# Early loading of ScalarE activation tables at phase boundaries through a shared warm-up helper

A Trainium2 kernel in raw Bass, reviewed for correctness before it was run.

## The reference

~~~python
import numpy as np
import jax
import jax.numpy as jnp
def _softmax(x, axis=-1):
    return jax.nn.softmax(x, axis=axis)
def _gelu(x):
    return jax.nn.gelu(x, approximate=True)
def _silu(x):
    return jax.nn.silu(x)
def _sigmoid(x):
    return jax.nn.sigmoid(x)
def _layernorm(x, axis=-1, eps=1e-05):
    m = jnp.mean(x, axis=axis, keepdims=True)
    v = jnp.var(x, axis=axis, keepdims=True)
    return (x - m) / jnp.sqrt(v + eps)
def _scatter_add(tgt, idx, src, axis=0):
    return tgt.at[idx].add(src)
def _segment_sum(src, seg, n):
    return jax.ops.segment_sum(src, seg, n)
kernel_name = 'mk_decoder_preln_d1_seqx_r4_8d13db'
def setup_inputs(seed: int=0):
    np.random.seed(seed)
    _w = jnp.asarray
    def _rec_inputs():
        import jax
        import jax.numpy as jnp
        _rk = jax.random.key(seed)
        x = -0.0002928 + 1 * jax.random.normal(jax.random.fold_in(_rk, 1), (1, 2048, 256), jnp.float32)
        _lenS = 2048 - jax.random.randint(jax.random.fold_in(_rk, 7), (1,), 0, max(1, 2048 // 4) + 1, jnp.int32)
        _lenS2 = 1601 - jax.random.randint(jax.random.fold_in(_rk, 8), (1,), 0, max(1, 1601 // 4) + 1, jnp.int32)
        _ctx_1024P = jax.random.normal(jax.random.fold_in(_rk, 11), (1, 16, 256), jnp.float32)
        _ctx_1024c = jax.random.dirichlet(jax.random.fold_in(_rk, 511), 0.3 * jnp.ones((16,), jnp.float32), (1, 1601))
        _ctx_1024t = jnp.einsum('bsk,bkd->bsd', _ctx_1024c, _ctx_1024P)
        _ctx_1024t = _ctx_1024t * jax.lax.rsqrt(jnp.mean(jnp.square(_ctx_1024t)) + 1e-12) * 0.953939
        ctx_1024 = -1.39393e-06 + 0.999914 * (_ctx_1024t + 0.3 * jax.random.normal(jax.random.fold_in(_rk, 611), (1, 1601, 256), jnp.float32))
        _validS = jnp.arange(2048)[None, :] < _lenS[:, None]
        _validS2 = jnp.arange(1601)[None, :] < _lenS2[:, None]
        _causal = jnp.tril(jnp.ones((2048, 2048), dtype=bool))
        mask_BxS2_ik0 = jnp.where(jnp.broadcast_to(_validS2[:, :], (1, 1601)), 0, 1).astype(jnp.int32)
        return (x, ctx_1024, mask_BxS2_ik0)
    x, ctx_1024, mask_BxS2_ik0 = _rec_inputs()
    def _L0_attn_setup():
        import jax, jax.numpy as jnp
        import numpy as np
        def _rope_tables(T, d):
            half = d // 2
            i = jnp.arange(half, dtype=jnp.float32)
            theta = 10000.0 ** (-2.0 * i / d)
            m = jnp.arange(T, dtype=jnp.float32)[:, None]
            ang = m * theta[None, :]
            return (jnp.cos(ang), jnp.sin(ang))
        def _rotate(v, cos, sin):
            B, T, d = v.shape
            half = d // 2
            v2 = v.reshape(B, T, half, 2)
            even, odd = (v2[..., 0], v2[..., 1])
            c = cos[None, :, :]
            s = sin[None, :, :]
            new_even = even * c - odd * s
            new_odd = even * s + odd * c
            return jnp.stack([new_even, new_odd], axis=-1).reshape(B, T, d)
        key = jax.random.key(seed)
        k1, k2, k3, k4 = jax.random.split(key, 4)
        B, T, d = (4, 512, 256)
        x = jax.random.normal(k1, (B, T, d), dtype=jnp.float32)
        scale = 0.02
        Wq = jax.random.normal(k2, (d, d), dtype=jnp.float32) * scale
        Wk = jax.random.normal(k3, (d, d), dtype=jnp.float32) * scale
        Wv = jax.random.normal(k4, (d, d), dtype=jnp.float32) * scale
        return {'x': x, 'Wq': Wq, 'Wk': Wk, 'Wv': Wv}
    _L0_attn_all = _L0_attn_setup()
    _L0_attn_in = {k: v for k, v in _L0_attn_all.items() if k in ('Wq', 'Wk', 'Wv')}
    del _L0_attn_all
    def _L0_xattn_setup():
        import jax, jax.numpy as jnp
        import numpy as np
        B, SQ, SKV, D, H = (2, 512, 512, 256, 16)
        W = D // H
        def _heads(x):
            b, s, _ = x.shape
            return x.reshape(b, s, H, W).transpose(0, 2, 1, 3)
        key = jax.random.key(seed)
        ks = jax.random.split(key, 10)
        s = 1.0 / np.sqrt(D)
        return {'x_q': jax.random.normal(ks[0], (B, SQ, D), jnp.float32), 'x_k': jax.random.normal(ks[1], (B, SKV, D), jnp.float32), 'x_v': jax.random.normal(ks[2], (B, SKV, D), jnp.float32), 'mask': jax.random.randint(ks[3], (B, SKV), 0, 2, jnp.int32), 'Wq': jax.random.normal(ks[4], (D, D), jnp.float32) * s, 'bq': jnp.zeros((D,), jnp.float32), 'Wk': jax.random.normal(ks[5], (D, D), jnp.float32) * s, 'bk': jnp.zeros((D,), jnp.float32), 'Wv': jax.random.normal(ks[6], (D, D), jnp.float32) * s, 'bv': jnp.zeros((D,), jnp.float32)}
    _L0_xattn_all = _L0_xattn_setup()
    _L0_xattn_in = {k: v for k, v in _L0_xattn_all.items() if k in ('Wq', 'bq', 'Wk', 'bk', 'Wv', 'bv')}
    del _L0_xattn_all
    def _L0_ffn_setup():
        import jax, jax.numpy as jnp
        import numpy as np
        B, S, D_MODEL, D_HIDDEN = (4, 512, 256, 1024)
        def act_quant(x):
            scale = 127.0 / jnp.clip(jnp.max(jnp.abs(x), axis=-1, keepdims=True), 1e-05)
            return jnp.clip(jnp.round(x * scale), -128, 127) / scale
        def weight_quant(w):
            scale = 1.0 / jnp.clip(jnp.mean(jnp.abs(w)), 1e-05)
            return jnp.clip(jnp.round(w * scale), -1, 1) / scale
        def bit_linear(x, w):
            xq = x + jax.lax.stop_gradient(act_quant(x) - x)
            wq = w + jax.lax.stop_gradient(weight_quant(w) - w)
            return jnp.einsum('bsd,hd->bsh', xq, wq)
        def depthwise_conv1d(x_bcl, w, b):
            y = jax.lax.conv_general_dilated(x_bcl, w, window_strides=(1,), padding=[(1, 1)], dimension_numbers=('NCH', 'OIH', 'NCH'), feature_group_count=x_bcl.shape[1])
            return y + b[None, :, None]
        key = jax.random.key(seed)
        ks = jax.random.split(key, 5)
        lim1 = 1.0 / np.sqrt(D_MODEL)
        lim2 = 1.0 / np.sqrt(D_HIDDEN)
        limc = 1.0 / np.sqrt(3.0)
        return {'x': jax.random.normal(ks[0], (B, S, D_MODEL), dtype=jnp.float32), 'w1': jax.random.uniform(ks[1], (D_HIDDEN, D_MODEL), jnp.float32, -lim1, lim1), 'conv_w': jax.random.uniform(ks[2], (D_HIDDEN, 1, 3), jnp.float32, -limc, limc), 'conv_b': jax.random.uniform(ks[3], (D_HIDDEN,), jnp.float32, -limc, limc), 'w2': jax.random.uniform(ks[4], (D_MODEL, D_HIDDEN), jnp.float32, -lim2, lim2)}
    _L0_ffn_all = _L0_ffn_setup()
    _L0_ffn_in = {k: v for k, v in _L0_ffn_all.items() if k in ('w1', 'conv_w', 'conv_b', 'w2')}
    del _L0_ffn_all
    return {'x': x, 'ctx_1024': ctx_1024, 'mask_BxS2_ik0': mask_BxS2_ik0, 'L0_attn_Wq': _L0_attn_in['Wq'], 'L0_attn_Wk': _L0_attn_in['Wk'], 'L0_attn_Wv': _L0_attn_in['Wv'], 'L0_xattn_Wq': _L0_xattn_in['Wq'], 'L0_xattn_bq': _L0_xattn_in['bq'], 'L0_xattn_Wk': _L0_xattn_in['Wk'], 'L0_xattn_bk': _L0_xattn_in['bk'], 'L0_xattn_Wv': _L0_xattn_in['Wv'], 'L0_xattn_bv': _L0_xattn_in['bv'], 'L0_ffn_w1': _L0_ffn_in['w1'], 'L0_ffn_conv_w': _L0_ffn_in['conv_w'], 'L0_ffn_conv_b': _L0_ffn_in['conv_b'], 'L0_ffn_w2': _L0_ffn_in['w2']}
def reference(x, ctx_1024, mask_BxS2_ik0, L0_attn_Wq, L0_attn_Wk, L0_attn_Wv, L0_xattn_Wq, L0_xattn_bq, L0_xattn_Wk, L0_xattn_bk, L0_xattn_Wv, L0_xattn_bv, L0_ffn_w1, L0_ffn_conv_w, L0_ffn_conv_b, L0_ffn_w2):
    import jax
    import jax.numpy as jnp
    def _L0_attn_ref(x, Wq, Wk, Wv):
        import jax, jax.numpy as jnp
        import numpy as np
        def _rope_tables(T, d):
            half = d // 2
            i = jnp.arange(half, dtype=jnp.float32)
            theta = 10000.0 ** (-2.0 * i / d)
            m = jnp.arange(T, dtype=jnp.float32)[:, None]
            ang = m * theta[None, :]
            return (jnp.cos(ang), jnp.sin(ang))
        def _rotate(v, cos, sin):
            B, T, d = v.shape
            half = d // 2
            v2 = v.reshape(B, T, half, 2)
            even, odd = (v2[..., 0], v2[..., 1])
            c = cos[None, :, :]
            s = sin[None, :, :]
            new_even = even * c - odd * s
            new_odd = even * s + odd * c
            return jnp.stack([new_even, new_odd], axis=-1).reshape(B, T, d)
        B, T, d = x.shape
        cos, sin = _rope_tables(T, d)
        Q = jnp.einsum('btd,ed->bte', x, Wq)
        K = jnp.einsum('btd,ed->bte', x, Wk)
        V = jnp.einsum('btd,ed->bte', x, Wv)
        Qr = _rotate(Q, cos, sin)
        Kr = _rotate(K, cos, sin)
        scores = jnp.einsum('bqd,bkd->bqk', Qr, Kr) / jnp.sqrt(jnp.float32(d))
        mask = jnp.tril(jnp.ones((T, T), dtype=bool), k=1)
        scores = jnp.where(mask[None, :, :], scores, -jnp.inf)
        attn = jax.nn.softmax(scores, axis=-1)
        out = jnp.einsum('bqk,bkd->bqd', attn, V)
        return out
    def _L0_xattn_ref(x_q, x_k, x_v, mask, Wq, bq, Wk, bk, Wv, bv):
        import jax, jax.numpy as jnp
        import numpy as np
        B, SQ, SKV, D, H = (2, 512, 512, 256, 16)
        W = D // H
        def _heads(x):
            b, s, _ = x.shape
            return x.reshape(b, s, H, W).transpose(0, 2, 1, 3)
        q = _heads(x_q @ Wq.T + bq)
        k = _heads(x_k @ Wk.T + bk)
        v = _heads(x_v @ Wv.T + bv)
        scores = jnp.einsum('bhqw,bhkw->bhqk', q, k) / np.sqrt(W).astype(np.float32)
        m = mask[:, None, None, :].astype(scores.dtype)
        scores = scores - 10000.0 * (1.0 - m)
        p = jax.nn.softmax(scores, axis=-1)
        h = jnp.einsum('bhqk,bhkw->bhqw', p, v)
        return h.transpose(0, 2, 1, 3).reshape(x_q.shape[0], x_q.shape[1], D)
    def _L0_ffn_ref(x, w1, conv_w, conv_b, w2):
        import jax, jax.numpy as jnp
        import numpy as np
        B, S, D_MODEL, D_HIDDEN = (4, 512, 256, 1024)
        def act_quant(x):
            scale = 127.0 / jnp.clip(jnp.max(jnp.abs(x), axis=-1, keepdims=True), 1e-05)
            return jnp.clip(jnp.round(x * scale), -128, 127) / scale
        def weight_quant(w):
            scale = 1.0 / jnp.clip(jnp.mean(jnp.abs(w)), 1e-05)
            return jnp.clip(jnp.round(w * scale), -1, 1) / scale
        def bit_linear(x, w):
            xq = x + jax.lax.stop_gradient(act_quant(x) - x)
            wq = w + jax.lax.stop_gradient(weight_quant(w) - w)
            return jnp.einsum('bsd,hd->bsh', xq, wq)
        def depthwise_conv1d(x_bcl, w, b):
            y = jax.lax.conv_general_dilated(x_bcl, w, window_strides=(1,), padding=[(1, 1)], dimension_numbers=('NCH', 'OIH', 'NCH'), feature_group_count=x_bcl.shape[1])
            return y + b[None, :, None]
        h = bit_linear(x, w1)
        h = depthwise_conv1d(h.transpose(0, 2, 1), conv_w, conv_b)
        h = h.transpose(0, 2, 1)
        h = jax.nn.silu(h)
        return bit_linear(h, w2)
    x = x + _L0_attn_ref(_layernorm(x, axis=-1), L0_attn_Wq, L0_attn_Wk, L0_attn_Wv)
    x = x + _L0_xattn_ref(_layernorm(x, axis=-1), ctx_1024, ctx_1024, mask_BxS2_ik0, L0_xattn_Wq, L0_xattn_bq, L0_xattn_Wk, L0_xattn_bk, L0_xattn_Wv, L0_xattn_bv)
    x = x + _L0_ffn_ref(_layernorm(x, axis=-1), L0_ffn_w1, L0_ffn_conv_w, L0_ffn_conv_b, L0_ffn_w2)
    return x
_drawn_inputs = setup_inputs
def setup_inputs(seed=0):
    import zlib
    import numpy as np
    out = dict(_drawn_inputs(seed))
    spreads = {'L0_xattn_bq': (0.0, 0.449), 'L0_xattn_bk': (0.0, 0.8), 'L0_xattn_bv': (0.0, 0.1)}
    factors = {'L0_attn_Wq': 8.0, 'L0_attn_Wk': 8.0, 'L0_attn_Wv': 3.261}
    for name, (base, spread) in spreads.items():
        noise = np.random.default_rng([zlib.crc32(name.encode()), seed]).standard_normal(out[name].shape)
        drawn = base * np.exp(spread * noise) if base else spread * noise
        out[name] = jnp.asarray(drawn.astype(out[name].dtype))
    for name, factor in factors.items():
        out[name] = (out[name] * factor).astype(out[name].dtype)
    return out
~~~

## The kernel before

This version passed the check below.

Parts that the change does not touch are left out, as marked.

~~~python
from contextlib import ExitStack
import numpy as np
import concourse.bass as bass
from concourse import mybir
P = 128
T = 2048
D = 256
TILES = T // P
CH = D // P
S2 = 1601
KT = (S2 + P - 1) // P
LAST = S2 - (KT - 1) * P
H = 16
W = D // H
F = 1024
FT = F // P
BANK = 512
QB = T // BANK
HG = 4
GROUPS = H // HG
EPS = 1e-5
QMAX = 127.0
TINY = 1e-5
ROUND = 12582912.0
MASKED = -3.0e38
PARTS = 6
MASK_ROW = PARTS * W
C_ROW = MASK_ROW + 3
ROWS = C_ROW + 2
FW = 104
# ... lines 31 to 33 left out
ALU = mybir.AluOpType
ACT = mybir.ActivationFunctionType
AX = mybir.AxisListType
# ... lines 37 to 49 left out
def build(nc, x, ctx_in, mask, wa, wx, bx, w1, w2, cw, cb, cos, sin, out):
    with ExitStack() as whole:
        def sb(stack, name, shape, dt=F32):
            return stack.enter_context(nc.sbuf_tensor(name, shape, dt))
        def ps(stack, name, shape, dt=F32):
            return stack.enter_context(nc.psum_tensor(name, shape, dt))
        def sem(name):
            return whole.enter_context(nc.semaphore(name))
        x_sb = sb(whole, "x_sb", [P, TILES, D])
        ctx_sb = sb(whole, "ctx_sb", [P, KT, D])
        wx_sb = sb(whole, "wx_sb", [P, CH, 3, D])
        bx_sb = sb(whole, "bx_sb", [P, 3, D])
        mask_i = sb(whole, "mask_i", [P, KT], I32)
        ident = sb(whole, "ident", [P, P])
        ident_b = sb(whole, "ident_b", [P, P], BF16)
        w1q = sb(whole, "w1q", [P, CH, F], BF16)
        w2q = sb(whole, "w2q", [P, FT, D], BF16)
        wmean = sb(whole, "wmean", [P, 2])
        wmean_inv = sb(whole, "wmean_inv", [P, 2])
        cw_sb = sb(whole, "cw_sb", [P, FT, 3])
        cb_sb = sb(whole, "cb_sb", [P, FT])
        stats = sb(whole, "stats", [P, TILES, 6])
        meanvar = sb(whole, "meanvar", [P, TILES, 2])
        var_eps = sb(whole, "var_eps", [P, TILES])
        std = sb(whole, "std", [P, TILES])
        rstd = sb(whole, "rstd", [P, TILES])
        mask_loaded = sem("mask_loaded")
        ctx_loaded = sem("ctx_loaded")
        wx_loaded = sem("wx_loaded")
        dve_own = sem("dve_own")
        pool_own = sem("pool_own")
        act_own = sem("act_own")
        v_steps = Steps(nc.vector, dve_own)
        p_steps = Steps(nc.gpsimd, pool_own)
        a_steps = Steps(nc.scalar, act_own)
        PER = TILES // QB
        def transpose_group(pe, src, bank, c, t0):
            for t in range(PER):
                last = nc.tensor.transpose(bank[:, t * P:(t + 1) * P], src[:, t0 + t, c * P:(c + 1) * P], ident[:])
            return last
        with ExitStack() as attn:
            qT = sb(attn, "qT", [P, CH, T])
            kT = sb(attn, "kT", [P, CH, T])
            v_sb = sb(attn, "v_sb", [P, TILES, D])
            w1f = sb(attn, "w1f", [P, CH * F])
            w2f = sb(attn, "w2f", [P, FT * D])
            causal = sb(attn, "causal", [P, P + 1], BF16)
            with ExitStack() as st:
                normed = sb(st, "normed1", [P, TILES, D])
                normedT = sb(st, "normedT1", [P, CH, T])
                wa_sb = sb(st, "wa_sb", [P, CH, 3, D])
                cos_sb = sb(st, "cos_sb", [P, T])
# ... lines 102 to 105 left out
                wabs = sb(st, "wabs", [P, 2])
                tp = [ps(st, f"tp1_{i}", [P, BANK]) for i in range(2)]
                even_ps = [ps(st, f"even_ps{i}", [P, BANK]) for i in range(2)]
                odd_ps = [ps(st, f"odd_ps{i}", [P, BANK]) for i in range(2)]
                v_ps = [ps(st, f"v_ps{i}", [P, BANK]) for i in range(2)]
                x_loaded = [sem(f"x_loaded{c}") for c in range(QB)]
                wa_loaded = sem("wa_loaded")
# ... lines 113 to 129 left out
                def _(sp):
# ... lines 131 to 136 left out
                    sp.dma_start(w2f[:].rearrange("p (c f) -> p c f", c=FT), w2).then_inc(ffn_loaded, 16)
                    sp.dma_start(cw_sb[:], cw).then_inc(ffn_loaded, 16)
                    sp.dma_start(cb_sb[:], cb).then_inc(ffn_loaded, 16)
                    sp.dma_start(ctx_sb[:, 0:KT - 1, :], ctx_in[0:(KT - 1) * P, :].rearrange("(t p) d -> p t d", p=P)).then_inc(ctx_loaded, 16)
                    sp.dma_start(ctx_sb[0:LAST, KT - 1, :], ctx_in[(KT - 1) * P:S2, :]).then_inc(ctx_loaded, 16)
# ... lines 142 to 145 left out
                def _(act):
# ... lines 147 to 152 left out
                    def norm_root(c):
                        part = slice(c * PER, (c + 1) * PER)
                        act.wait_ge(var1, c + 1)
                        nc.scalar.activation(std[:, part], var_eps[:, part], ACT.Sqrt).then_inc(std1, 1)
                    norm_root(0)
                    copy_normedT(0)
# ... lines 159 to 171 left out
                def _(pool):
                    nc.gpsimd.memset(ident[:], 0.0).then_inc(consts, 1)
                    nc.gpsimd.memset(ident_b[:], 0.0).then_inc(consts, 1)
                    nc.gpsimd.memset(causal[:], 0.0).then_inc(consts, 1)
                    nc.gpsimd.memset(ones_f[:], 1.0).then_inc(consts, 1)
# ... lines 177 to 263 left out
                            n = 2 * tb + j
                            if n >= 2:
                                pe.wait_ge(v_copied, n - 1)
                            for t in range(2):
                                for c in range(CH):
                                    last = nc.tensor.matmul(v_ps[n % 2][:, t * D:(t + 1) * D], normedT[:, c, (2 * n + t) * P:(2 * n + t + 1) * P],
                                                            wa_sb[:, c, 2, :], start=c == 0, stop=c == CH - 1)
                            last.then_inc(v_full, 1)
            with ExitStack() as st:
                probs = [sb(st, f"probs2_{i}", [P, T]) for i in range(2)]
                probsT = sb(st, "probsT", [P, 4, BANK])
                neg_max = sb(st, "neg_max", [P, TILES])
                bias = sb(st, "bias", [P, TILES])
                total = sb(st, "total", [P, TILES])
                total_inv = sb(st, "total_inv", [P, TILES])
                warm = sb(st, "warm", [P, 1])
                w_round = sb(st, "w_round", [P, CH * F])
                s_ps = ps(st, "s_ps", [P, T])
                tp = [ps(st, f"tp2_{i}", [P, BANK]) for i in range(2)]
                o_ps = [ps(st, f"o2_ps{i}", [P, BANK]) for i in range(2)]
                probs_clear = sem("probs_clear")
                s_full = sem("s_full")
                bias_ready = sem("bias_ready")
                probs_ready = sem("probs_ready")
                tp_full = sem("tp2_full")
                tp_copied = [sem("tp2_copied_act"), sem("tp2_copied_dve")]
                pv_done = sem("pv_done")
                x1_done = sem("x1_done")
                block = st.enter_context(nc.Block())
                SCALE = float(D) ** -0.5
                def width(i):
# ... lines 295 to 310 left out
                def _(pe):
                    def scores(i):
# ... lines 313 to 315 left out
                        for b in range((wide + BANK - 1) // BANK):
# ... lines 317 to 320 left out
                            if hi > lo:
                                nc.tensor.matmul(s_ps[:, lo:hi], ident_b[:], causal[:, lo - i * P:hi - i * P], start=False, stop=False)
                            last = nc.tensor.matmul(s_ps[:, cols], q[:, 1, :], kT[:, 1, cols], start=False, stop=True)
                        last.then_inc(s_full, 1)
                    def transposes(g):
# ... lines 326 to 328 left out
                        for n, j in enumerate(tiles):
                            last = nc.tensor.transpose(tp[g % 2][:, n * P:(n + 1) * P], probs[i % 2][:, j * P:(j + 1) * P], ident[:])
                        last.then_inc(tp_full, 1)
                    def values(g):
# ... lines 333 to 354 left out
                    if g >= 4:
                        engine.wait_ge(pv_done, g - 3)
                    n = len(groups[g][1]) * P
                    copy(probsT[:, g % 4, 0:n], tp[g % 2][:, 0:n]).then_inc(tp_copied[copier[g]], 1)
                @block.scalar
                def _(act):
                    def exps(i):
                        act.wait_ge(bias_ready, i + 1)
                        if i < 4:
                            act.wait_ge(probs_clear, i + 1)
                        if i >= 2:
                            act.wait_ge(tp_full, through[i - 2])
                        wide = width(i)
                        nc.scalar.activation(probs[i % 2][:, 0:wide], s_ps[:, 0:wide], ACT.Exp, bias=bias[:, i:i + 1],
                                             scale=SCALE, accum_out=total[:, i:i + 1]).then_inc(probs_ready, 1)
                    nc.scalar.activation(warm[:], rstd[:, 0:1], ACT.Exp)
                    exps(0)
                    for i in range(TILES):
                        for n, g in enumerate(own(i, 0) + [None] * 2):
                            if n == 2 and i + 1 < TILES:
                                exps(i + 1)
                            if g is not None:
                                copy_group(act, lambda o, s: nc.scalar.activation(o, s, ACT.Copy), g)
                @block.vector
                def _(dve):
                    def row_max(i):
                        dve.wait_ge(s_full, i + 1)
                        v_steps.then(nc.vector.tensor_reduce(neg_max[:, i:i + 1], s_ps[:, 0:width(i)], AX.X, ALU.max, negate=True))
                        nc.vector.tensor_scalar(bias[:, i:i + 1], neg_max[:, i:i + 1], SCALE, None, ALU.mult).then_inc(bias_ready, 1)
                    def residual(i):
                        dve.wait_ge(probs_ready, i + 1)
                        v_steps.then(nc.vector.reciprocal(total_inv[:, i:i + 1], total[:, i:i + 1]))
                        dve.wait_ge(pv_done, through[i])
                        nc.vector.scalar_tensor_tensor(x_sb[:, i, :], o_ps[i % 2][:, 0:D], total_inv[:, i:i + 1], x_sb[:, i, :],
                                                       ALU.mult, ALU.add).then_inc(x1_done, 1)
                        dve.wait_ge(x1_done, i + 1)
                        v_steps.then(nc.vector.bn_stats(stats[:, i, :], x_sb[:, i, :]))
                        nc.vector.bn_aggr(meanvar[:, i, :], stats[:, i, :])
                    row_max(0)
                    for i in range(TILES):
# ... lines 395 to 402 left out
                def _(pool):
                    near = 3 * P
                    for cols in (slice(0, near), slice(near, T)):
                        for i in range(2):
                            nc.gpsimd.memset(probs[i][:, cols], 0.0).then_inc(probs_clear, 1)
                    for n, (src, dst) in enumerate(((w1f, w1q), (w2f, w2q))):
                        flat = dst[:].rearrange("p a b -> p (a b)")
                        p_steps.then(nc.gpsimd.tensor_scalar(w_round[:], src[:], wmean_inv[:, n:n + 1], 1.0, ALU.mult, ALU.min))
                        p_steps.then(nc.gpsimd.tensor_scalar(w_round[:], w_round[:], -1.0, ROUND, ALU.max, ALU.add))
                        p_steps.then(nc.gpsimd.tensor_scalar(flat, w_round[:], ROUND, None, ALU.subtract))
        quantiser = Levels(nc, x_sb, stats, meanvar, rstd, std, wmean, sb(whole, "levels", [P, TILES, D], BF16),
                           {name: sb(whole, name, [P, TILES]) for name in ("peak", "raw_peak", "quant", "inverse", "dequant")}, sem, v_steps)
        with ExitStack() as cross:
            key_feats = sb(cross, "key_feats", [P, H, KT * P], BF16)
            values_sb = sb(cross, "values_sb", [P, KT, H, 2 * W])
            q_all = sb(cross, "q_all", [P, TILES, D])
            q_tok = sb(cross, "q_tok", [P, QT, HG, FW], BF16)
            splits = QuerySplits(nc, q_all, q_tok, sb(cross, "q_rest", [P, QT, HG * W]), sb(cross, "q_rest2", [P, QT, HG * W]), sem)
            with ExitStack() as st:
                normed = [sb(st, f"normed2_{i}", [P, PER, D]) for i in range(2)]
# ... lines 423 to 428 left out
                NFK = 4
# ... lines 430 to 457 left out
                NCG = len(ctx_groups) * CH
# ... lines 459 to 463 left out
                def _(act):
                    act.wait_ge(var2, 1)
                    nc.scalar.activation(std[:], var_eps[:], ACT.Sqrt).then_inc(std2, 1)
                    for n in range(NCG):
                        act.wait_ge(tp_full, n + 1)
# ... lines 469 to 483 left out
                            nc.scalar.activation(key_tok[b][0:k, :, 0:W], k_f[0:k, b, :].rearrange("p (h w) -> p h w", h=H),
                                                 ACT.Copy).then_inc(high_ready, 1)
                        if 1 <= s <= KT:
                            k, b = keys_in(s - 1), (s - 1) % NFK
                            act.wait_ge(rest_ready, s)
                            nc.scalar.activation(key_tok[b][0:k, :, W:2 * W], k_rest[0:k, b, :].rearrange("p (h w) -> p h w", h=H),
                                                 ACT.Copy).then_inc(middle_ready, 1)
                        if s >= 2:
                            k, b = keys_in(s - 2), (s - 2) % NFK
                            act.wait_ge(rest2_ready, s - 1)
                            act.wait_ge(middle_ready, s - 1)
                            nc.scalar.activation(key_tok[b][0:k, :, 2 * W:3 * W], k_rest[0:k, b, :].rearrange("p (h w) -> p h w", h=H),
                                                 ACT.Copy).then_inc(tok_ready, 1)
                            nc.scalar.activation(key_tok[b][0:k, :, 3 * W:5 * W], key_tok[b][0:k, :, 0:2 * W], ACT.Copy).then_inc(tok_ready, 1)
                            nc.scalar.activation(key_tok[b][0:k, :, 5 * W:6 * W], key_tok[b][0:k, :, 0:W], ACT.Copy).then_inc(tok_ready, 1)
                @block.gpsimd
                def _(pool):
                    p_steps.then(nc.gpsimd.memset(values_sb[:, :, :, W:2 * W], 0.0))
                    nc.gpsimd.memset(values_sb[:, :, :, W:W + 1], 1.0)
                    for b in range(NFK):
                        nc.gpsimd.memset(key_tok[b][:], 0.0)
                    p_steps.then(nc.gpsimd.memset(q_tok[:], 1.0))
                    for b in range(NFK):
                        nc.gpsimd.memset(key_tok[b][:, :, C_ROW:ROWS], 1.0).then_inc(mask_done, 1)
                    pool.wait_ge(q_ready, PER)
                    splits.split(pool, 0, 0, 0)
                    for s in range(KT + 1):
                        if s < KT:
                            k, b = keys_in(s), s % NFK
                            pool.wait_ge(high_ready, s + 1)
                            nc.gpsimd.tensor_tensor(k_rest[0:k, b, :].rearrange("p (h w) -> p h w", h=H), k_f[0:k, b, :].rearrange("p (h w) -> p h w", h=H),
# ... lines 515 to 521 left out
                def _(dve):
# ... lines 523 to 532 left out
                    dve.wait_ge(std2, 1)
                    v_steps.then(nc.vector.reciprocal(rstd[:], std[:]))
                    dve.wait_ge(bq_ready, 1)
                    def norm(tb):
                        if tb >= 2:
                            dve.wait_ge(tp_full, NCG + (tb - 1) * CH)
                        for t in range(PER):
                            tt = tb * PER + t
                            nc.vector.tensor_scalar(normed[tb % 2][:, t, :], x_sb[:, tt, :], meanvar[:, tt, 0:1], rstd[:, tt:tt + 1],
                                                    ALU.subtract, ALU.mult).then_inc(normed2, 1)
                    def queries(tb):
# ... lines 544 to 578 left out
                def _(pe):
# ... lines 580 to 611 left out
                    def feats(kt):
# ... lines 613 to 615 left out
                        for half in range(2):
# ... lines 617 to 619 left out
                            for h in range(H // 2):
                                last = nc.tensor.transpose(kf_ps[n % 2][0:ROWS, h, :], key_tok[b][:, half * H // 2 + h, 0:ROWS], ident_b[:])
                            last.then_inc(kf_full, 1)
                    for kt in range(KT):
                        k = keys_in(kt)
                        if kt >= 2:
                            pe.wait_ge(kv_read, 2 * (kt - 1))
                        for c in range(CH):
                            last = nc.tensor.matmul(kv_ps[kt % 2][0:k, :], ctxT[:, c, kt * P:kt * P + k],
                                                    wx_sb[:, c, 1:3, :].rearrange("p a d -> p (a d)"), start=c == 0, stop=c == CH - 1)
                        last.then_inc(kv_full, 1)
                        if kt >= 3:
                            feats(kt - 3)
                    queries(QB - 1)
                    for kt in range(KT - 3, KT):
                        feats(kt)
            cross_attention(nc, x_sb, key_feats, values_sb, splits, quantiser, stats, ident, ident_b, sb, ps, sem)
        feed_forward(nc, x_sb, out, ident, ident_b, w1q, w2q, cw_sb, cb_sb, quantiser, sb, ps, sem, v_steps)
QT = BANK // P
ROUNDS = QB * GROUPS
STEPS = KT
CHUNKS = 4
NMAX = QT * HG * CHUNKS
OUT_STEP = 2
FEATS_STEP = STEPS - 6
FINISH_STEP = STEPS - 4
MAX_STEP = STEPS - 2
LEAD = OUT_STEP + 1 + QT
BLOCK_STEPS = GROUPS * STEPS
PRO_EVENTS = 5
BANKS = 3
SCORES_BLOCK = BLOCK_STEPS * HG
MAX_BLOCK = NMAX * GROUPS
# ... lines 653 to 694 left out
class Levels:
    def __init__(self, nc, x_sb, stats, meanvar, rstd, std, wmean, levels, rows, sem, v_steps):
        self.nc, self.x_sb, self.stats, self.meanvar, self.rstd, self.std = nc, x_sb, stats, meanvar, rstd, std
        self.wmean, self.levels, self.rows, self.v_steps = wmean, levels, rows, v_steps
# ... lines 699 to 712 left out
    def roots(self, act, tiles, count):
        part = slice(tiles.start, tiles.stop)
        act.wait_ge(self.var_ready, count)
        self.nc.scalar.activation(self.std[:, part], self.std[:, part], ACT.Sqrt).then_inc(self.std_ready, 1)
    def scales(self, part, n, ready):
        nc, then = self.nc, self.v_steps.then
# ... lines 719 to 743 left out
EARLY = QB - 1
EARLY_STEP = OUT_STEP + 1
# ... lines 746 to 763 left out
            nc.gpsimd.tensor_scalar(part(n).rearrange("p t h w -> p (t h) w"), part(m).rearrange("p t h w -> p (t h) w"), 1.0, 0.0, ALU.mult, ALU.add).then_inc(tok_ready, 1)
        if not isinstance(count, int) or count:
            hold(self.tok_used, count)
        nc.gpsimd.tensor_copy(part(0), src).then_inc(parts_ready, 1)
        hold(parts_ready, count * 4 + 1)
        nc.gpsimd.tensor_tensor(rest, src, part(0), ALU.subtract).then_inc(parts_ready, 1)
        again(1, 0)
        again(2, 0)
        hold(parts_ready, count * 4 + 2)
        nc.gpsimd.tensor_copy(part(3), rest).then_inc(parts_ready, 1)
        hold(parts_ready, count * 4 + 3)
        nc.gpsimd.tensor_tensor(rest2, rest, part(3), ALU.subtract).then_inc(parts_ready, 1)
        again(4, 3)
        hold(parts_ready, count * 4 + 4)
        nc.gpsimd.tensor_copy(part(5), rest2).then_inc(tok_ready, 1)
def cross_attention(nc, x_sb, key_feats, values_sb, splits, quantiser, stats, ident, ident_b, sb, ps, sem):
    with ExitStack() as st:
        q_feats = [sb(st, f"q_feats{g}", [P, HG, BANK], BF16) for g in range(GROUPS)]
        probs = [sb(st, f"xprobs{i}", [P, HG, BANK]) for i in range(2)]
        part_max = sb(st, "part_max", [P, QT * HG, CHUNKS])
        neg_max = sb(st, "xneg_max", [P, QT, HG])
        neg_rest = sb(st, "neg_rest", [P, QT, HG])
        max_tok = sb(st, "max_tok", [P, QT, 2, HG], BF16)
        max_rows = sb(st, "max_rows", [2 * HG, BANK], BF16)
        outT = sb(st, "outT", [P, BANK])
        total_inv = sb(st, "xtotal_inv", [P, QT, HG])
        normal = sb(st, "normal", [P, QT, HG, W])
        s_ps = [ps(st, f"xs_ps{i}", [P, BANK]) for i in range(BANKS)]
        m_ps = [ps(st, f"m_ps{i}", [P, BANK]) for i in range(BANKS)]
        o_ps = ps(st, "xo_ps", [P, BANK])
        misc = ps(st, "misc", [P, BANK])
        misc_b = misc[:].bitcast(BF16)
        def last_round(s):
# ... lines 797 to 801 left out
        CREDIT = 2
        BANK_CREDIT = BANKS + 1
        q_tok, tok_ready, tok_used = splits.q_tok, splits.tok_ready, splits.tok_used
        scores_ready = sem("scores_ready")
        exps_done = sem("exps_done")
# ... lines 807 to 840 left out
        def _(act):
# ... lines 842 to 863 left out
            def step(s):
                keys = keys_in(s.k)
                act.wait_ge(values_done, s.n + 1)
                for h in range(HG):
                    act.wait_ge(scores_ready, s.n * HG + h + 1)
                    nc.scalar.activation(probs[s.local % 2][0:keys, h, :], score_bank(s, h)[0:keys, :], ACT.Exp).then_inc(exps_done, 1)
                if s.k == 0 and s.has(0) and not (s.static and s.round == 0):
                    copy_out(s.round - 1)
                if s.k in (FEATS_STEP, FEATS_STEP + 1) and s.has(2):
                    r = s.k - FEATS_STEP
                    feats((s.g + 2) % GROUPS, r, s.event(f"feats{r}"))
                if s.k == MAX_STEP and s.has(1):
                    rows(s.round + 1, s.event("max"))
                if s.static and s.round == ROUNDS - 1 and s.k == EARLY_STEP + 1:
                    quantiser.roots(act, range(EARLY * QT), 1)
            run_steps(act, step)
            copy_out(ROUNDS - 1)
        @block.vector
        def _(dve):
            dve.sem_inc(max_read, BANK_CREDIT)
            def maxes(js, g, base):
                for j in js:
                    c = chunk(j % CHUNKS)
                    h, t = j // (CHUNKS * QT), j // CHUNKS % QT
                    dve.wait_ge(max_mm, base + j + 1)
                    nc.vector.tensor_reduce(part_max[:, t * HG + h, j % CHUNKS:j % CHUNKS + 1], m_ps[(g * NMAX + j) % BANKS][:, 0:c.stop - c.start], AX.X,
                                            ALU.max).then_inc(max_read, 1)
            def finish_max(count):
                dve.wait_ge(max_read, (count + 1) * NMAX + BANK_CREDIT)
                nc.vector.tensor_reduce(neg_max[:], part_max[:].rearrange("p (t h) c -> p t h c", t=QT), AX.X, ALU.max, negate=True).then_inc(neg_ready, 1)
                dve.wait_ge(neg_ready, count * 3 + 1)
                nc.vector.tensor_copy(max_tok[:, :, 0, :], neg_max[:]).then_inc(neg_ready, 1)
                dve.wait_ge(neg_ready, count * 3 + 2)
# ... lines 897 to 899 left out
            def residual(t0, g, count, event):
# ... lines 901 to 906 left out
                dve.wait_ge(misc_free, event + 2)
                heads = x_sb[:, bass.ds(t0, QT), g * HG * W:(g + 1) * HG * W]
                nc.vector.tensor_tensor(heads, heads, normal[:].rearrange("p t h w -> p t (h w)"), ALU.add).then_inc(x2_ready, 1)
            def moments(tile, count):
                dve.wait_ge(x2_ready, count)
                nc.vector.bn_stats(stats[:, bass.ds(tile, 1), :].rearrange("p a s -> p (a s)"),
                                   x_sb[:, bass.ds(tile, 1), :].rearrange("p a d -> p (a d)")).then_inc(quantiser.moments_done, 1)
            maxes(range(NMAX), 0, 0)
            finish_max(0)
            for k in range(FINISH_STEP + 1, STEPS):
                maxes(max_work(k)[1], 1, NMAX)
            def step(s):
# ... lines 919 to 928 left out
                if s.static and s.round == ROUNDS - 1 and s.k == EARLY_STEP:
                    dve.wait_ge(quantiser.moments_done, EARLY * QT)
                    quantiser.variances(range(EARLY * QT))
                    dve.wait_ge(quantiser.std_ready, 1)
                    for b in range(EARLY):
                        quantiser.normalise(dve, b, splits.q_all[:, b * QT:(b + 1) * QT, :])
# ... lines 935 to 939 left out
        def _(pe):
# ... lines 941 to 957 left out
            def maxes(js, g, base):
                for j in js:
# ... lines 960 to 963 left out
                    nc.tensor.matmul(m_ps[u % BANKS][:, 0:c.stop - c.start], q_feats[g][0:C_ROW, h, t * P:(t + 1) * P],
                                     key_feats[0:C_ROW, g * HG + h, c], start=True, stop=True).then_inc(max_mm, 1)
            def outs(count, event):
                pe.wait_ge(out_copied, count + 2)
# ... lines 968 to 984 left out
            def scores(s, heads):
                keys = keys_in(s.k)
                for h in heads:
# ... lines 988 to 991 left out
                    else:
                        pe.wait_ge(exps_done, s.n * HG + h + 1 - since(s.local * HG + h, SCORES_BLOCK) + BANK_CREDIT)
                    nc.tensor.matmul(score_bank(s, h)[0:keys, :], key_feats[0:ROWS, s.g * HG + h, s.k * P:s.k * P + keys],
                                     q_feats[s.g][0:ROWS, h, :], start=True, stop=True).then_inc(scores_ready, 1)
            def values(g, k, n, count):
# ... lines 997 to 1000 left out
                for h in range(HG):
                    last = nc.tensor.matmul(o_ps[h * 32:(h + 1) * 32, :], values_sb[0:keys, k, g * HG + h, :],
                                            probs[(g * STEPS + k) % 2][0:keys, h, :],
                                            start=k == 0, stop=k == STEPS - 1, tile_position=(0, h * 32))
# ... lines 1005 to 1020 left out
                    outs(s.round - 1, s.event("out"))
                if s.k in (FEATS_STEP, FEATS_STEP + 1) and s.has(2):
                    r = s.k - FEATS_STEP
                    feats((s.g + 2) % GROUPS, r, s.round + 2, s.event(f"feats{r}"))
                if s.k == MAX_STEP and s.has(1):
                    max_rows_up(s.round + 1, s.event("max"))
                if s.k:
                    values(s.g, s.k - 1, s.n - 1, s.round)
                elif not (s.static and s.round == 0):
                    values((s.g - 1) % GROUPS, STEPS - 1, s.n - 1, s.round - 1)
                maxes(js[3:], g, base)
            run_steps(pe, step)
            values(GROUPS - 1, STEPS - 1, ROUNDS * STEPS - 1, ROUNDS - 1)
            outs(ROUNDS - 1, FINAL_EVENT)
FINAL_EVENT = PRO_EVENTS - 1 + 4 * ROUNDS - 5
def feed_forward(nc, x_sb, out, ident, ident_b, w1q, w2q, cw_sb, cb_sb, quantiser, sb, ps, sem, v_steps):
    PER = TILES // QB
    HALF = T // 2
    with ExitStack() as ffn:
        act_out = sb(ffn, "act_out", [P, FT, T])
        levelsT = sb(ffn, "levelsT", [P, CH, T], BF16)
        scale_bc = sb(ffn, "scale_bc", [P, T])
        biggest = sb(ffn, "biggest", [P, T])
        spread = sb(ffn, "spread", [P, TILES, P])
        quant, dequant, raw_peak, levels = quantiser.quant, quantiser.dequant, quantiser.raw_peak, quantiser.levels
        def spread_rows(src, ready, part):
            nc.vector.tensor_copy(spread[:, part, :], src[:, part].rearrange("p (t a) -> p t a", a=1).to_broadcast([P, part.stop - part.start, P])).then_inc(ready, 1)
        def transpose_tiles(bank, src, t0):
            for t in range(PER):
                last = nc.tensor.transpose(bank[:, t * P:(t + 1) * P], src[:, t0 + t, :], ident[:])
            return last
        with ExitStack() as st:
            normed = sb(st, "normed5", [P, PER, D])
            tp = [ps(st, f"tp5_{i}", [P, BANK]) for i in range(4)]
            lt = [ps(st, f"lt{i}", [P, HALF], BF16) for i in range(4)]
            spread_ready = sem("spread_ready")
            tp_full = sem("tp5_full")
# ... lines 1058 to 1061 left out
            def _(dve):
                quantiser.variances(last_tiles)
                for n in range(QB - 1):
                    spread_rows(dequant, spread_ready, slice(n * PER, (n + 1) * PER))
                dve.wait_ge(quantiser.std_ready, 2)
                quantiser.normalise(dve, QB - 1, normed[:])
                spread_rows(dequant, spread_ready, slice((QB - 1) * PER, TILES))
            @block.scalar
            def _(act):
                quantiser.roots(act, last_tiles, 2)
                def copy_levels(half):
                    for c in range(CH):
                        n = half * CH + c
                        act.wait_ge(lt_full, n + 1)
                        nc.scalar.activation(levelsT[:, c, half * HALF:(half + 1) * HALF], lt[n][:], ACT.Copy)
                def copy_scales(n):
                    act.wait_ge(tp_full, n + 1)
                    nc.scalar.activation(scale_bc[:, n * BANK:(n + 1) * BANK], tp[n][:], ACT.Copy)
                copy_levels(0)
                for n in range(QB - 1):
                    copy_scales(n)
                copy_levels(1)
                copy_scales(QB - 1)
            @block.gpsimd
            def _(pool):
                quantiser.finish(pool, QB - 1, normed)
            @block.tensor
            def _(pe):
                def levels_up(half):
                    pe.wait_ge(quantiser.levels_ready, TILES // 2 * (half + 1))
                    for c in range(CH):
                        for t in range(TILES // 2):
                            last = nc.tensor.transpose(lt[half * CH + c][:, t * P:(t + 1) * P], levels[:, half * TILES // 2 + t, c * P:(c + 1) * P], ident_b[:])
                        last.then_inc(lt_full, 1)
                def scales_up(n):
# ... lines 1097 to 1103 left out
        NHID = 3
        with ExitStack() as st:
            hidden = [sb(st, f"hidden{i}", [P, T + 2]) for i in range(NHID)]
            conv = [sb(st, f"conv{i}", [P, T]) for i in range(2)]
            magnitude = sb(st, "magnitude", [P, T])
            h_ps = [ps(st, f"h_ps{i}", [P, T]) for i in range(2)]
            edges = sem("edges_clear")
            scaled_direct = sem("scaled_direct")
            DIRECT = (0, 4)
            COPIED = tuple(f for f in range(FT) if f not in DIRECT)
            POOL_CENTRE = (4,)
            ACT_CENTRE = tuple(f for f in range(FT) if f not in POOL_CENTRE)
            HALVED = (0, FT - 1)
# ... lines 1117 to 1156 left out
            def _(act):
# ... lines 1158 to 1165 left out
                for f in range(FT + 1):
                    for i, (a, b) in enumerate(pieces(f)):
                        if f < FT and f in ACT_CENTRE:
# ... lines 1169 to 1171 left out
                            nc.scalar.activation(conv[f % 2][:, a:b], hidden[f % NHID][:, 1 + a:1 + b], ACT.Identity, bias=cb_sb[:, f:f + 1],
                                                 scale=cw_sb[:, f, 1:2]).then_inc(centre, 1)
                    if f + 2 < FT:
                        copy(f + 2)
# ... lines 1176 to 1186 left out
            def _(pool):
# ... lines 1188 to 1190 left out
                for f in range(FT):
                    for i, (a, b) in enumerate(pieces(f)):
# ... lines 1193 to 1196 left out
                        if f in POOL_CENTRE:
                            wait_scaled(pool, f, i)
                            if f >= 2:
                                pool.wait_ge(silu_done, until(f - 2))
                            nc.gpsimd.tensor_scalar(conv[f % 2][:, a:b], mid, cw_sb[:, f, 1:2], cb_sb[:, f:f + 1], ALU.mult, ALU.add).then_inc(pool_centre, 1)
            @block.vector
            def _(dve):
# ... lines 1204 to 1230 left out
        with ExitStack() as st:
# ... lines 1232 to 1283 left out
            def _(dve):
# ... lines 1285 to 1293 left out
                def residual(quarter):
                    for tile in range(quarter * PER, (quarter + 1) * PER):
                        dve.wait_ge(y_full, tile // 2 + 1)
                        nc.vector.scalar_tensor_tensor(x_sb[:, tile, :], y_ps[tile // 2 % 4][:, tile % 2 * D:(tile % 2 + 1) * D], dequant[:, tile:tile + 1],
                                                       x_sb[:, tile, :], ALU.mult, ALU.add).then_inc(y_read, 1)
                for quarter in range(QB):
                    dve.wait_ge(tp_copied, quarter + 1)
# ... lines 1301 to 1307 left out
            def _(sp):
                for c in range(QB):
                    sp.wait_ge(y_read, PER * (c + 1))
                    sp.dma_start(out[c * BANK:(c + 1) * BANK, :].rearrange("(t p) d -> p t d", p=P), x_sb[:, c * PER:(c + 1) * PER, :]).then_inc(stored, 16)
                sp.wait_ge(stored, 16 * QB)
def rotation_tables():
# ... lines 1314 to 1317 left out
def kernel(**inputs):
# ... lines 1319 to 1346 left out
    for name, value in arrays.items():
        value = np.ascontiguousarray(value)
        feed[name + "_dram"] = value
        args[name] = nc.dram_tensor(name + "_dram", value.shape, mybir.dt.from_np(value.dtype), kind="ExternalInput").ap()
    out = nc.dram_tensor("out_dram", (T, D), F32, kind="ExternalOutput").ap()
# ... lines 1352 to 1355 left out
~~~

## The change

Each phase starts with a different ScalarE function (Exp, Sqrt or Silu), so its first real activation pays for a table switch on the critical path. The change turns the existing one-column warm-up activation into a helper, `preload(function)`, whose scratch tile `warm` lives for the whole kernel. The helper is called where ScalarE runs out of work at the end of a phase, and before the copies that open the feed-forward. The next phase then finds its table already in place. The results go to scratch only, so no computed value should change.

~~~diff
--- before.py
+++ after.py
@@ -82,8 +82,11 @@
         v_steps = Steps(nc.vector, dve_own)
         p_steps = Steps(nc.gpsimd, pool_own)
         a_steps = Steps(nc.scalar, act_own)
         PER = TILES // QB
+        warm = sb(whole, "warm", [P, 1])
+        def preload(function):
+            nc.scalar.activation(warm[:], rstd[:, 0:1], function)
         def transpose_group(pe, src, bank, c, t0):
             for t in range(PER):
                 last = nc.tensor.transpose(bank[:, t * P:(t + 1) * P], src[:, t0 + t, c * P:(c + 1) * P], ident[:])
             return last
@@ -275,9 +278,8 @@
                 neg_max = sb(st, "neg_max", [P, TILES])
                 bias = sb(st, "bias", [P, TILES])
                 total = sb(st, "total", [P, TILES])
                 total_inv = sb(st, "total_inv", [P, TILES])
-                warm = sb(st, "warm", [P, 1])
                 w_round = sb(st, "w_round", [P, CH * F])
                 s_ps = ps(st, "s_ps", [P, T])
                 tp = [ps(st, f"tp2_{i}", [P, BANK]) for i in range(2)]
                 o_ps = [ps(st, f"o2_ps{i}", [P, BANK]) for i in range(2)]
@@ -366,16 +368,17 @@
                             act.wait_ge(tp_full, through[i - 2])
                         wide = width(i)
                         nc.scalar.activation(probs[i % 2][:, 0:wide], s_ps[:, 0:wide], ACT.Exp, bias=bias[:, i:i + 1],
                                              scale=SCALE, accum_out=total[:, i:i + 1]).then_inc(probs_ready, 1)
-                    nc.scalar.activation(warm[:], rstd[:, 0:1], ACT.Exp)
+                    preload(ACT.Exp)
                     exps(0)
                     for i in range(TILES):
                         for n, g in enumerate(own(i, 0) + [None] * 2):
                             if n == 2 and i + 1 < TILES:
                                 exps(i + 1)
                             if g is not None:
                                 copy_group(act, lambda o, s: nc.scalar.activation(o, s, ACT.Copy), g)
+                    preload(ACT.Sqrt)
                 @block.vector
                 def _(dve):
                     def row_max(i):
                         dve.wait_ge(s_full, i + 1)
@@ -495,8 +498,9 @@
                             nc.scalar.activation(key_tok[b][0:k, :, 2 * W:3 * W], k_rest[0:k, b, :].rearrange("p (h w) -> p h w", h=H),
                                                  ACT.Copy).then_inc(tok_ready, 1)
                             nc.scalar.activation(key_tok[b][0:k, :, 3 * W:5 * W], key_tok[b][0:k, :, 0:2 * W], ACT.Copy).then_inc(tok_ready, 1)
                             nc.scalar.activation(key_tok[b][0:k, :, 5 * W:6 * W], key_tok[b][0:k, :, 0:W], ACT.Copy).then_inc(tok_ready, 1)
+                    preload(ACT.Exp)
                 @block.gpsimd
                 def _(pool):
                     p_steps.then(nc.gpsimd.memset(values_sb[:, :, :, W:2 * W], 0.0))
                     nc.gpsimd.memset(values_sb[:, :, :, W:W + 1], 1.0)
@@ -632,10 +636,10 @@
                             feats(kt - 3)
                     queries(QB - 1)
                     for kt in range(KT - 3, KT):
                         feats(kt)
-            cross_attention(nc, x_sb, key_feats, values_sb, splits, quantiser, stats, ident, ident_b, sb, ps, sem)
-        feed_forward(nc, x_sb, out, ident, ident_b, w1q, w2q, cw_sb, cb_sb, quantiser, sb, ps, sem, v_steps)
+            cross_attention(nc, x_sb, key_feats, values_sb, splits, quantiser, preload, stats, ident, ident_b, sb, ps, sem)
+        feed_forward(nc, x_sb, out, ident, ident_b, w1q, w2q, cw_sb, cb_sb, quantiser, preload, sb, ps, sem, v_steps)
 QT = BANK // P
 ROUNDS = QB * GROUPS
 STEPS = KT
 CHUNKS = 4
@@ -775,9 +779,9 @@
         nc.gpsimd.tensor_tensor(rest2, rest, part(3), ALU.subtract).then_inc(parts_ready, 1)
         again(4, 3)
         hold(parts_ready, count * 4 + 4)
         nc.gpsimd.tensor_copy(part(5), rest2).then_inc(tok_ready, 1)
-def cross_attention(nc, x_sb, key_feats, values_sb, splits, quantiser, stats, ident, ident_b, sb, ps, sem):
+def cross_attention(nc, x_sb, key_feats, values_sb, splits, quantiser, preload, stats, ident, ident_b, sb, ps, sem):
     with ExitStack() as st:
         q_feats = [sb(st, f"q_feats{g}", [P, HG, BANK], BF16) for g in range(GROUPS)]
         probs = [sb(st, f"xprobs{i}", [P, HG, BANK]) for i in range(2)]
         part_max = sb(st, "part_max", [P, QT * HG, CHUNKS])
@@ -877,8 +881,9 @@
                 if s.static and s.round == ROUNDS - 1 and s.k == EARLY_STEP + 1:
                     quantiser.roots(act, range(EARLY * QT), 1)
             run_steps(act, step)
             copy_out(ROUNDS - 1)
+            preload(ACT.Sqrt)
         @block.vector
         def _(dve):
             dve.sem_inc(max_read, BANK_CREDIT)
             def maxes(js, g, base):
@@ -1032,9 +1037,9 @@
             run_steps(pe, step)
             values(GROUPS - 1, STEPS - 1, ROUNDS * STEPS - 1, ROUNDS - 1)
             outs(ROUNDS - 1, FINAL_EVENT)
 FINAL_EVENT = PRO_EVENTS - 1 + 4 * ROUNDS - 5
-def feed_forward(nc, x_sb, out, ident, ident_b, w1q, w2q, cw_sb, cb_sb, quantiser, sb, ps, sem, v_steps):
+def feed_forward(nc, x_sb, out, ident, ident_b, w1q, w2q, cw_sb, cb_sb, quantiser, preload, sb, ps, sem, v_steps):
     PER = TILES // QB
     HALF = T // 2
     with ExitStack() as ffn:
         act_out = sb(ffn, "act_out", [P, FT, T])
@@ -1076,8 +1081,9 @@
                         nc.scalar.activation(levelsT[:, c, half * HALF:(half + 1) * HALF], lt[n][:], ACT.Copy)
                 def copy_scales(n):
                     act.wait_ge(tp_full, n + 1)
                     nc.scalar.activation(scale_bc[:, n * BANK:(n + 1) * BANK], tp[n][:], ACT.Copy)
+                preload(ACT.Silu)
                 copy_levels(0)
                 for n in range(QB - 1):
                     copy_scales(n)
                 copy_levels(1)
~~~

## The check

The check is the build for the chip, then a run in the instruction-level simulator with its race detector on. The run must end, and the outputs must be finite and agree with the reference within bounds. The ways it can end:

A. it passes
B. a data race: two accesses to the same memory (SBUF, PSUM or DRAM) that nothing orders, a PSUM bank conflict among them
C. a semaphore race: a wait that different increments can meet, or an increment or clear that is not ordered with a wait and can change what the wait sees
D. deadlock or hang: instructions wait on each other for ever, whether the build finds the cycle, the simulator stops, or the run times out
E. NaN or inf turns up in an output or on the way
F. wrong values: finite, but they differ from the reference by more than the check allows
G. a read of memory that was never written or still holds another tile's data, or an access out of bounds
H. the build refuses the kernel: no space, an operand or instruction that the hardware rules do not allow, or a check of the builder such as low-precision accumulation
I. the chip stops the program with an error

## The review, before the run

Every new call is `nc.scalar.activation(warm[:], rstd[:, 0:1], function)`. It has no wait and no increment, so semaphore counts are unchanged. What can break is the ordering of `warm` and of `rstd` column 0, plus space and numerics.

**`warm`.** Only ScalarE writes it and nothing reads it. The self-attention block writes it twice, Exp first and Sqrt last. Between them, `exps(0)` raises `probs_ready`, which leads through the transposes and `tp_full` back to ScalarE waits, so the first write is complete. The other blocks write it once each. The old warm-up already read `rstd` from an earlier block without a wait, and block boundaries order these accesses.

**`rstd`, self-attention block.** VectorE writes `neg_max`, `bias`, `total_inv`, `x_sb`, `stats` and `meanvar` in the code shown. The next `rstd` write shown is in the key/query block, behind `std2`. Safe.

**`rstd`, key/query block.** VectorE writes it with `v_steps.then(nc.vector.reciprocal(rstd[:], std[:]))`, before the norms, queries and keys. By the end, ScalarE has read all 13 tiles of `k_f`. VectorE must have produced those later in its program, since they need the bias add from PSUM. The read therefore follows the write. Safe if that elided producer is VectorE, as it appears.

**`rstd`, cross-attention block.** This place deserves the least trust. In the last round at `EARLY_STEP` (3), VectorE runs `quantiser.variances(range(EARLY * QT))`, waits for `std_ready` 1, and calls `quantiser.normalise` for b = 0, 1, 2.

`Levels` receives `rstd` and `std`. The third layernorm needs a fresh reciprocal, so `normalise` must write `rstd` for tiles 0 to 11, column 0 included. That write comes after ScalarE's `roots` at step 4. The edge through `std_ready` runs ScalarE to VectorE only.

ScalarE then executes steps 5 to 12, `copy_out(ROUNDS - 1)` and `preload(ACT.Sqrt)`, which reads `rstd[:, 0:1]`. An edge back from VectorE is needed.
- The waits shown in `step` are `values_done` and `scores_ready`, both from TensorE.
- TensorE's scores and values in that round depend on `exps_done`, which ScalarE raises.
- `s.has(1)` and `s.has(2)` are false in the last round, so there is no max or feats exchange to carry a VectorE count.
- TensorE's `outs(ROUNDS - 1, FINAL_EVENT)` may wait for a VectorE release of `misc`. It is issued after the last `values`, and `copy_out` precedes it, so ScalarE does not depend on it.
- `residual` and `finish` run on VectorE and GpSimd and feed nothing back to ScalarE.

No chain orders the reciprocal of column 0 before the preload's read. About nine steps of four Exps separate them in time, so the value would normally be settled. A happens-before detector does not credit elapsed time. The doubt left is the elided bodies of `normalise` and `copy_out`.

**`rstd`, feed-forward.** VectorE normalises only the last block, columns 12 to 15, while `preload(ACT.Silu)` reads column 0. The columns are disjoint, and the earlier write lies behind a block boundary. Safe.

**Space.** `warm` costs 4 bytes per partition, perhaps 32 after padding, now in every phase. By a rough sum, key/query setup has about 1.3 to 1.5 KiB spare of about 208 KiB. The hidden-layer part of the feed-forward has about 8 KiB.

**Numerics and tables.** `rstd` is finite, positive and, for these inputs, of order 1 wherever it is settled, so Exp, Sqrt and Silu of it are finite. The scratch is never consumed. The Trainium skill page "ScalarE: Activation LUTs" says the compiler back end inserts a table load before each activation that needs one, so an extra function call cannot leave a later activation on the wrong table.

**Arguments.** Both signatures and both calls gained `preload` in the same position.

Chances: A 20%, B 71%, C 2%, D 1%, E 1%, F 1%, G 1%, H 2%, I 1%.

Forecast: B

## The result

The version failed with a data race.

~~~text
RaceCondition: Single-core race (core 0)
READ(rstd) without proper synchronization with prior op WRITE(rstd) which is DVE instruction #1462, but this READ is only synchronized with DVE instructions through #1461.
Prior Instruction I-6107 : DVE Reciprocal wait:S[std3_ready]>=1 out=[dt.float32@rstd_set:[[16, 128], [1, 4]]] in=[dt.float32@std_set:[[16, 128], [1, 4]]]  update:S[dve_own]++1
Current Instruction I-4286 : ACT Activation out=[dt.float32@warm_set:[[1, 128], [1, 1]]] in=[dt.float32@rstd_set:[[16, 128], [1, 1]], 0, 1, 0] func=ActivationFunctionType.Sqrt 
~~~

## The repair

A later version passed the same check. Against the failing version:

~~~diff
--- before.py
+++ after.py
@@ -79,19 +79,19 @@
         dve_own = sem("dve_own")
         pool_own = sem("pool_own")
         act_own = sem("act_own")
         v_steps = Steps(nc.vector, dve_own)
         p_steps = Steps(nc.gpsimd, pool_own)
         a_steps = Steps(nc.scalar, act_own)
         PER = TILES // QB
         warm = sb(whole, "warm", [P, 1])
         def preload(function):
-            nc.scalar.activation(warm[:], rstd[:, 0:1], function)
+            nc.scalar.activation(warm[:], ident[:, 0:1], function)
         def transpose_group(pe, src, bank, c, t0):
             for t in range(PER):
                 last = nc.tensor.transpose(bank[:, t * P:(t + 1) * P], src[:, t0 + t, c * P:(c + 1) * P], ident[:])
             return last
         with ExitStack() as attn:
             qT = sb(attn, "qT", [P, CH, T])
             kT = sb(attn, "kT", [P, CH, T])
             v_sb = sb(attn, "v_sb", [P, TILES, D])
             w1f = sb(attn, "w1f", [P, CH * F])
~~~

## Why

**The fault.** The helper reads a live buffer: `nc.scalar.activation(warm[:], rstd[:, 0:1], function)`. It carries no wait. One new call stands at the end of ScalarE's program in the cross-attention block, as `preload(ACT.Sqrt)` after `copy_out(ROUNDS - 1)`. In that block VectorE rewrites `rstd` for the third layernorm, and nothing tells ScalarE when that write is done.

**Which call.** The failing version has two Sqrt preloads. The reported write waits on `std3_ready` reaching 1. That fits `dve.wait_ge(quantiser.std_ready, 1)`, and ScalarE raises that count in `quantiser.roots(act, range(EARLY * QT), 1)` inside cross-attention. The self-attention preload comes before those roots in ScalarE's own program, so the reported read is the cross-attention one.

**The order of events.** `EARLY_STEP` is `OUT_STEP + 1`, which is 3.
- In the last round at step 3, VectorE computes the variances and then waits for `std_ready`.
- At step 4 ScalarE executes `roots`. It waits on `var_ready`, a VectorE count, takes the square roots and raises `std_ready`.
- VectorE then executes the reciprocal. Its output pattern `[[16, 128], [1, 4]]` shows four of the 16 columns. The reported conflict with a read of column 0 fits the first block, tiles 0 to 3.
- ScalarE goes on through steps 5 to 12 and the last copy, then reads column 0.

The crossing at step 4 carries VectorE's variances to ScalarE and ScalarE's roots to VectorE. The reciprocal comes after both. The detector says that the read is "only synchronized with DVE instructions through #1461", while the reciprocal is #1462. The last known edge thus ends one VectorE instruction short. The `var_ready` wait in `roots` is the edge that fits, although the lines that raise `var_ready` are left out. The reciprocal does increment `dve_own`, but the preload does not wait on it.

**The repair.** One line changes: the source becomes `ident[:, 0:1]`. The code shown clears `ident` with a GpSimd memset in the first block, and the later blocks, as far as they are shown, only read it. Every `preload` call stands in a later block, so a block boundary separates the writes of `ident` from every preload's read. The conflicting pair no longer exists, so this cures the race and does not hide it. An identity column holds zeros and a one, on which Exp, Sqrt and Silu are finite. The result still goes to `warm`, which nothing reads.

The passing run also clears the rest of the change: the longer life of `warm`, the added parameters and the positions of the calls all stayed as they were.

**Not settled.** The message holds one report, so it does not show whether another preload of `rstd` would also have been flagged. The Silu call reads column 0 while VectorE normalises columns 12 to 15, and looks free of conflict. A ScalarE wait on the reciprocal's count before the preload should also order the pair, but it would tie ScalarE to VectorE for a value that nobody uses (not run).

## On a chip

By the code, this pair would do no harm on a chip: the read value passes through Sqrt into `warm`, which no instruction reads, so an old or a new `rstd` gives the same output. The Trainium skill page "SBUF — State Buffer" gives ScalarE its own SBUF ports and names only the pair that VectorE shares with GpSimd as a point of engine contention, so the overlap should not stall ScalarE either. The checker is right that nothing orders the accesses, and the same gap in front of a value that is used would be a real fault.

## The review in hindsight

The review chose the right letter and named the exact pair. The deciding step was to ask for an edge in the right direction: "The edge through `std_ready` runs ScalarE to VectorE only." It then looked for a return path through TensorE's scores and values, the feats and max exchanges, `outs` and `residual`, and found none that ScalarE waits on before the preload.

It also refused to take the roughly nine steps between write and read as an ordering. The detector confirmed this by reporting the read as one VectorE instruction short.

That `normalise` writes `rstd` was an inference from the constructor's arguments, marked as a doubt; the message confirms it, one reciprocal covering four columns. No real flaw affects the forecast. The review could have noted that the `var_ready` wait in `roots` looks like the last VectorE-to-ScalarE edge, which would fix where the known order ends.

## What to carry to other kernels

A warm-up or dummy instruction still reads its operand, and a race detector treats that read like any other. When one is moved into a new phase, list every writer of its source in that phase and find a semaphore edge from each earlier write to the read, and from the read to each later write; an edge that runs against that order, or a long distance in time, does not count. A source written only in an earlier block and read afterwards, such as a constant, leaves less to check: that the boundary between the blocks orders that write before the read.
